# Transformer layer with layernorm, causal attention and a gated feed-forward network

A Trainium2 kernel in Tile, and a series of changes to it. Each change is traced through the code, then its result is given.

The kernel handles 4096 tokens in eight blocks of 512. Generators interleave the Q, K and V projections, row maxima, exponentials, value products and two feed-forward slots, and `in_order` keeps the Tensor engine in code order. After two blocks PSUM holds one two-bank tile `f`, five one-bank tiles `s`, and `opsum`; score and maximum matmuls work on 64-row halves, and `products2`, unless `whole`, fills the two banks of `f` from opposite row halves and then swaps them. Tile places the semaphores between engines, while `products2` orders each swap by a Sync dependency on `guard`, the name of a Vector or Scalar instruction that reads a later matmul. Float32r high and low parts carry the precision, and a runtime check of the feed-forward weights selects a plain float32 path if rounding changed any of them.

## The inputs

The reference program's inputs, by name, type and shape:

~~~text
L0_attn_x: float32 [1, 4096, 256]
L0_attn_gamma: float32 [256]
L0_attn_beta: float32 [256]
L0_attn_w_qkv: float32 [768, 256]
L0_ffn_w1_w: float32 [1024, 256]
L0_ffn_w1_s: float32 [1024]
L0_ffn_w2_w: float32 [1024, 256]
L0_ffn_w2_s: float32 [1024]
L0_ffn_h1_w: float32 [1024, 1024]
L0_ffn_h1_s: float32 [1024]
L0_ffn_h2_w: float32 [1024, 1024]
L0_ffn_h2_s: float32 [1024]
L0_ffn_w3_w: float32 [256, 1024]
L0_ffn_w3_s: float32 [256]
~~~

## The kernel

This version passes the check below.

~~~python
from contextlib import ExitStack, contextmanager
import concourse.bass as bass
import concourse.tile as tile
from concourse import mybir
from concourse.masks import make_identity
F32 = mybir.dt.float32
FR = mybir.dt.float32r
AF = mybir.ActivationFunctionType
ALU = mybir.AluOpType
AX = mybir.AxisListType
PSUM = bass.MemoryType.PSUM
DRAM = bass.MemoryType.DRAM
N, E, H, D = 4096, 256, 16, 16
HID = 1024
HALF = 512
EPS = 1e-5
P = 128
B = 512
KH = P // 2
NB = N // B
NQ = H // 4
KR = 50
QB = 4
EXTRA = 5.0
HOLD = 5
BACK = 0.06
PB = 7
SLOTS = 2
LAG = 3
MOST = 3
SLACK = 2.0
ORDER = (0, 1, 3, 4, 5, 6, 7, 2)
FIRST = 2
MM = 0.233
TRANSPOSE = 0.14
BLOCK = 84.0
NEG = -3e38
WEIGHTS = (("w1T", 2, HID), ("w2T", 2, HID), ("h1T", 8, HID), ("h2T", 8, HID), ("w3T", 8, E))
def tokens(ap):
    return ap.rearrange("(t p) e -> p t e", p=P)
class Layer:
    def __init__(self, tc, a):
        self.tc, self.nc, self.a = tc, tc.nc, a
        self.last = {}
    def pool(self, ctx, name, bufs=1, **kw):
        return ctx.enter_context(self.tc.tile_pool(name=name, bufs=bufs, reuse_waits="tile", **kw))
    def after(self, inst, name, kind=mybir.DependencyClass.NoSync):
        self.tc.add_manual_dep(
            inst, name, mybir.DependencyInfo(kind, mybir.DependencyReason.DATA), reason="in order"
        )
    @contextmanager
    def in_order(self, *engines):
        block = self.nc.cur_bb.bb
        start = len(block.instructions)
        yield
        last = {}
        for i in block.instructions[start:]:
            if i.engine in engines:
                if i.engine in last:
                    self.after(i, last[i.engine])
                last[i.engine] = i.name
    def chain(self, key):
        inst = self.nc.cur_bb.bb.instructions[-1]
        if key in self.last:
            self.after(inst, self.last[key])
        self.last[key] = inst.name
    def duo(self):
        return self.ps.tile([P, 2, B], F32, name="f", tag="f", bufs=4 if self.plain else 1)
    def single(self):
        if self.plain:
            return self.duo()[:, 0]
        return self.ps.tile([P, B], F32, name="s", tag="s", bufs=5)
    def free(self):
        while self.clock < self.taken and not self.plain:
            yield None, True
    def products2(self, outs, ops, cost, whole=False, again=False):
        n = len(ops[0])
        if self.plain or whole:
            i = 0
            for out, op in zip(outs, ops):
                for j, (w, x) in enumerate(op):
                    self.nc.tensor.matmul(out, w, x, start=j == 0, stop=j == n - 1)
                    i += 1
                    if i % 8 == 0 or i == 2 * n:
                        yield cost * ((i - 1) % 8 + 1), True
            return
        for turn in range(2):
            self.midway = turn == 1 or again
            while (turn or again) and (self.guard is None or self.apart < 3):
                yield None, True
            for j in range(n):
                for e in range(2):
                    rows = slice(P // 2 * e, P // 2 * (e + 1))
                    w, x = ops[e ^ turn][j]
                    self.nc.tensor.matmul(
                        outs[e ^ turn], w[rows], x[rows], start=turn == j == 0, stop=turn == 1 and j == n - 1
                    )
                    if (turn or again) and not j and not e:
                        self.after(self.nc.cur_bb.bb.instructions[-1], self.guard, mybir.DependencyClass.Sync)
                self.guard = None
                self.midway = turn == 0 or j < n - 1
                yield cost, j == n - 1
    def run(self):
        tc, nc, a = self.tc, self.nc, self.a
        with ExitStack() as ctx:
            dram = self.pool(ctx, "dram", space=DRAM)
            cst = self.pool(ctx, "cst")
            self.small = self.pool(ctx, "small", 4)
            self.qaug = [dram.tile([H, 48, B], F32, name=f"qaug{b}") for b in range(NB)]
            self.kaug = [dram.tile([H, KR, B], F32, name=f"kaug{b}") for b in range(NB)]
            self.vaug = [dram.tile([NQ, P, 4, 4, D + 1], F32, name=f"vaug{b}") for b in range(NB)]
            self.attn = [dram.tile([B, E], F32, name=f"attn{b}") for b in range(NB)]
            self.ident = cst.tile([P, P], F32, name="ident")
            make_identity(nc, self.ident)
            self.mhalf = cst.tile([P, 4], F32, name="mhalf")
            nc.gpsimd.memset(self.mhalf, -0.5)
            self.wbad = cst.tile([P, 22], F32, name="wbad")
            self.wseq = (
                [("glu", g, 0) for g in range(4)]
                + [(n, g, k) for n in ("h1T", "h2T") for g in range(4) for k in range(2)]
                + [("w3T", 0, k) for k in range(2)]
            )
            self.sc = {}
            for n in ("w1_s", "w2_s", "h1_s", "h2_s"):
                self.sc[n] = cst.tile([P, 8], F32, name=n)
            self.w1_half = cst.tile([P, 8], F32, name="w1_half")
            self.s3 = cst.tile([P, E], F32, name="s3")
            with ExitStack() as fctx, self.in_order(mybir.EngineType.PE):
                self.layer(fctx)
            bad = self.verdict(cst)
            with tc.If(bad > 0), ExitStack() as gctx:
                self.general(gctx)
    def scales(self):
        for n, t in self.sc.items():
            self.nc.sync.dma_start(t, self.a[n].rearrange("(c p) -> p c", p=P))
        self.nc.gpsimd.tensor_scalar(self.w1_half, self.sc["w1_s"], 0.5, None, ALU.mult)
        s3 = self.a["w3_s"].rearrange("(o f) -> o f", o=1)
        self.nc.sync.dma_start(self.s3, s3.broadcast_to([P, E]))
    def layernorm(self, dst, src):
        nc, small = self.nc, self.small
        mv = small.tile([P, 4, 2], F32, name="mv")
        for t in range(4):
            st = small.tile([P, 6], F32, name="st")
            nc.vector.bn_stats(st, src[:, t])
            nc.vector.bn_aggr(mv[:, t], st)
        ve = small.tile([P, 4], F32, name="ve")
        nc.gpsimd.tensor_scalar(ve, mv[:, :, 1], EPS, None, ALU.add)
        rs = small.tile([P, 4], F32, name="rs")
        nc.gpsimd.tensor_tensor(rs, ve, self.mhalf, ALU.pow)
        mr = small.tile([P, 4], F32, name="mr")
        nc.vector.scalar_tensor_tensor(mr, mv[:, :, 0], -1.0, rs, ALU.mult, ALU.mult)
        for t in range(4):
            nc.scalar.activation(dst[:, t], src[:, t], AF.Identity, bias=mr[:, t : t + 1], scale=rs[:, t : t + 1])
    def projections(self, ctx):
        nc, a = self.nc, self.a
        one = self.pool(ctx, "p1", side="right")
        wk = self.pool(ctx, "pw", 2, side="right")
        def norm(b):
            xb = wk.tile([P, 4, E], F32, name="xb")
            nc.sync.dma_start(xb, tokens(a["x"][b * B : (b + 1) * B]))
            self.layernorm(xb, xb)
            return xb
        def front(b, xb):
            xn = wk.tile([P, 2, B], F32, name="xn", bufs=1)
            for c in range(2):
                tp = self.single()
                for t in range(4):
                    nc.tensor.transpose(tp[:, t * P : (t + 1) * P], xb[:, t, c * P : (c + 1) * P], self.ident)
                nc.scalar.activation(
                    xn[:, c], tp, AF.Identity, bias=bet[:, c : c + 1], scale=gam[:, c : c + 1]
                )
                yield 4 * TRANSPOSE, True
            xh = wk.tile([P, 2, B], FR, name="xh")
            nc.vector.tensor_copy(xh, xn)
            xl = wk.tile([P, 2, B], FR, name="xl")
            nc.vector.tensor_tensor(xl, xn, xh.bitcast(F32), ALU.subtract)
            parts[b] = xh, xl
        w = one.tile([P, 2, 3 * E], F32, name="wqkv")
        nc.scalar.dma_start(w, a["wqkvT"].rearrange("(k p) f -> p k f", p=P))
        gam = one.tile([P, 2], F32, name="gam")
        nc.scalar.dma_start(gam, a["gamma"].rearrange("(c p) -> p c", p=P))
        bet = one.tile([P, 2], F32, name="bet")
        nc.scalar.dma_start(bet, a["beta"].rearrange("(c p) -> p c", p=P))
        parts = {}
        with self.tc.high_priority():
            xb = norm(0)
            yield from front(0, xb)
        xb = norm(1)
        wh = one.tile([P, 2, 3 * E], FR, name="wh")
        nc.vector.tensor_copy(wh, w)
        wl = one.tile([P, 2, 3 * E], FR, name="wl")
        nc.vector.tensor_tensor(wl, w, wh.bitcast(F32), ALU.subtract)
        ones = one.tile([32, B], F32, name="ones")
        nc.gpsimd.memset(ones, 1.0)
        vst = [one.tile([P, NQ, 4, 4, D + 1], F32, name=f"vst{i}") for i in range(2)]
        for v in vst:
            nc.gpsimd.memset(v, 1.0)
        for b in range(NB):
            xh, xl = parts.pop(b)
            prods = [(wh, xh, c) for c in range(2)] + [(wl, xh, c) for c in range(2)] + [(wh, xl, c) for c in range(2)]
            for off, dst, order in ((E, self.kaug, (0, 0, 1)), (0, self.qaug, (0, 1, 0))):
                yield from self.free()
                kp = self.duo()
                yield from self.products2(
                    [kp[:, T] for T in range(2)],
                    [[(wp[:, c, off + T * P : off + (T + 1) * P], xp[:, c]) for wp, xp, c in prods] for T in range(2)],
                    MM,
                )
                self.taken = self.clock + 4
                kh = wk.tile([P, 2, B], FR, name="kh")
                nc.scalar.copy(kh, kp)
                kl = wk.tile([P, 2, B], FR, name="kl")
                nc.vector.tensor_tensor(kl, kp, kh.bitcast(F32), ALU.subtract)
                for g, i in enumerate(order):
                    for T in range(2):
                        (nc.scalar if b == 0 and i == 0 else nc.sync).dma_start(
                            dst[b][8 * T : 8 * T + 8, 16 * g : 16 * g + 16, :], (kh, kl)[i][:, T].bitcast(F32)
                        )
                if dst is self.kaug:
                    nc.sync.dma_start(self.kaug[b][:, 48:KR, :], ones)
                    if b + 1 < NB:
                        yield from front(b + 1, xb)
                        if b + 2 < NB:
                            xb = norm(b + 2)
            v = vst[b % 2]
            yield from self.free()
            vps = self.duo().rearrange("p u (t e) -> p (u t) e", e=E)
            for t in range(2):
                yield from self.products2(
                    [vps[:, u] for u in (t, t + 2)],
                    [[(xp[:, c, u * P : (u + 1) * P], wp[:, c, 2 * E :]) for wp, xp, c in prods] for u in (t, t + 2)],
                    MM / 2, again=t == 1,
                )
            self.taken = self.clock + 3
            for t in range(4):
                nc.scalar.copy(v[:, :, t, :, 0:D], vps[:, t].rearrange("p (q h d) -> p q h d", q=NQ, d=D))
            nc.sync.dma_start(
                self.vaug[b].rearrange("q p t h d -> p q (t h d)"), v.rearrange("p q t h d -> p q (t h d)")
            )
            self.projected = b
            if self.plain:
                yield 0.0, True
    def layer(self, ctx):
        nc = self.nc
        actx, pctx, fctx = ExitStack(), ExitStack(), ctx
        ctx = actx
        one = self.pool(ctx, "a1")
        small = self.pool(ctx, "as", 3)
        mk = self.pool(ctx, "mk", 2)
        sk = self.pool(ctx, "sk", 2)
        qp = self.pool(ctx, "qp", QB)
        pp = self.pool(ctx, "pp", PB)
        wk = self.pool(ctx, "aw", 2)
        sctx = ExitStack()
        self.ps = self.pool(sctx, "sps", space=PSUM)
        self.plain = True
        self.guard = None
        self.apart = 0
        self.midway = False
        self.taken = 0
        self.projected = -1
        self.clock = 0
        self.hold = 0
        self.tail = False
        self.ahead = 0.0
        finished = set()
        queue = list(ORDER[:-1])
        slots = [None] * SLOTS
        turn = 0
        project = self.projections(pctx)
        def piece():
            nonlocal project, turn
            if project:
                for x in project:
                    return x
                project = None
                pctx.close()
                self.feed_pools(fctx)
            for _ in range(SLOTS):
                if not slots[turn] and queue and queue[0] in finished:
                    slots[turn] = self.feed(queue.pop(0), turn)
                if slots[turn]:
                    x = next(slots[turn], None)
                    if x is None:
                        slots[turn] = None
                    elif x[0] is not None or self.midway:
                        return x
                turn = (turn + 1) % SLOTS
            return None, True
        while self.projected < FIRST - 1:
            piece()
        sctx.close()
        ps = self.ps = self.pool(ctx, "aps", space=PSUM)
        self.plain = False
        pick_f = wk.tile([P, 2, P], F32, name="ao")
        nc.gpsimd.memset(pick_f, 0.0)
        tri_f = wk.tile([P, P], F32, name="ao")
        nc.gpsimd.memset(tri_f, NEG)
        for e in range(2):
            rows = slice(KH * e, KH * (e + 1))
            for i in range(2):
                nc.vector.tensor_copy(
                    pick_f[rows, i, KH * i : KH * (i + 1)], self.ident[rows, KH * e : KH * (e + 1)]
                )
            nc.gpsimd.memset(tri_f[rows, 0:KH], 0.0)
            nc.gpsimd.affine_select(
                out=tri_f[rows, 0:KH], in_=tri_f[rows, 0:KH], compare_op=ALU.is_ge, fill=NEG, base=0,
                pattern=[[-1, KH]], channel_multiplier=1,
            )
        pick = one.tile([P, 2, P], FR, name="pick")
        nc.vector.tensor_copy(pick, pick_f)
        tri = one.tile([P, P], FR, name="tri")
        nc.vector.tensor_copy(tri, tri_f)
        opsum = ps.tile([P, B], F32, name="opsum")
        nc.vector.memset(opsum, 0.0)
        self.scales()
        steps = [(qb, qd) for qb in ORDER for qd in range(NQ)]
        order = {
            "m": [(qb, qd, kb) for qb, qd in steps for kb in range(qb + 1)],
            "s": [(qb, qd, kb) for qb, qd in steps for kb in [qb] + list(range(qb))],
        }
        loaded, tiles = {"m": 0, "s": 0}, {}
        def fetch(kind, key):
            seq = order[kind]
            j = seq.index(key)
            while loaded[kind] < min(j + 2, len(seq)) and seq[loaded[kind]][2] <= self.projected:
                qb, qd, kb = nxt = seq[loaded[kind]]
                kt = (mk if kind == "m" else sk).tile([P, 2, B], FR, name=kind + "k")
                for e in range(2):
                    hs = slice(4 * qd + e, 4 * qd + 4, 2)
                    nc.sync.dma_start(
                        kt[KH * e : KH * e + KR].bitcast(F32), self.kaug[kb][hs].rearrange("r p t -> p r t")
                    )
                vt = None
                if kind == "s":
                    vt = sk.tile([P, 4, 4, D + 1], F32, name="vk")
                    nc.sync.dma_start(
                        vt.rearrange("p t h d -> p (t h d)"), self.vaug[kb][qd].rearrange("p t h d -> p (t h d)")
                    )
                tiles[kind, nxt] = kt, vt
                loaded[kind] += 1
            return tiles[kind, key]
        qtile = {}
        def row_max(qb, qd):
            nonlocal wa
            qt = qtile[qb, qd] = qp.tile([P, 2, B], FR, name="qt")
            for e in range(2):
                hs = slice(4 * qd + e, 4 * qd + 4, 2)
                nc.sync.dma_start(
                    qt[KH * e : KH * e + 48].bitcast(F32), self.qaug[qb][hs].rearrange("r p t -> p r t")
                )
            mp = small.tile([P, 2, 2, 4, NB], F32, name="mp")
            nc.gpsimd.memset(mp, NEG)
            for kb in range(qb + 1):
                kt, _ = fetch("m", (qb, qd, kb))
                for t in range(4):
                    k1 = (t + 1) * P if kb == qb else B
                    for r in range(2):
                        def half(e, kb=kb, kt=kt, t=t, k1=k1, r=r):
                            m = self.single()
                            rows = slice(KH * e, KH * e + 48)
                            whole = slice(KH * e, KH * (e + 1))
                            todo = [(m[:, :k1], qt[rows, r, t * P : (t + 1) * P], kt[rows, r, :k1])]
                            if kb == qb:
                                todo += [(m[:, k1 - P + KH * i : k1], pick[whole, i], tri[whole, : P - KH * i]) for i in range(2)]
                            def finish():
                                x = nc.vector.tensor_reduce(mp[:, r, e, t, kb : kb + 1], m[:, :k1], AX.X, ALU.max)
                                return x.ins.name
                            return todo, finish
                        yield half
                        wa += k1 / (2 * B)
            mx = small.tile([P, 2, 2, 4], F32, name="mx")
            nc.vector.tensor_reduce(mx.rearrange("p e r t -> p r e t"), mp, AX.X, ALU.max)
            def rows():
                tr = self.single()
                nc.tensor.transpose(tr[:16, :P], mx.rearrange("p e r t -> p (e r t)"), self.ident)
                nm = small.tile([16, P], F32, name="nm", bufs=2)
                nc.scalar.mul(nm, tr[:16, :P], -1.0)
                hl = small.tile([16, 2, P], FR, name="hl", bufs=2)
                nc.scalar.mul(hl[:, 0], tr[:16, :P], -1.0)
                nc.vector.tensor_tensor(hl[:, 1], nm, hl[:, 0].bitcast(F32), ALU.subtract)
                for e in range(2):
                    for g in range(2):
                        r0 = KH * e + 48 + g
                        nc.sync.dma_start(
                            qt[r0 : r0 + 1].bitcast(F32).rearrange("o r (t q) -> o (r t) q", q=P),
                            hl[8 * e : 8 * e + 8, g].bitcast(F32),
                        )
            late.append([self.clock + 5, rows])
        def scores(qb, qd, kb, t, *ends_of):
            qt = qtile[qb, qd]
            kt, _ = fetch("s", (qb, qd, kb))
            lo = t * P if kb == qb else 0
            pt, done = [], []
            for r in range(2):
                p = pp.tile([P, 2, B], F32, name="p")
                pt.append(p)
                def half(e, r=r, p=p):
                    s = self.single()
                    rows = slice(KH * e, KH * e + KR)
                    def finish():
                        nonlocal left
                        x = nc.scalar.activation(p[:, e, lo:], s[:, lo:], AF.Exp, scale=0.25).ins.name
                        self.chain("table")
                        done.append(e)
                        if len(done) % 2:
                            return x
                        if kb == qb:
                            nc.gpsimd.affine_select(
                                out=p[:, :, lo : lo + P], in_=p[:, :, lo : lo + P], compare_op=ALU.is_ge,
                                fill=0.0, base=0, pattern=[[0, 2], [1, P]], channel_multiplier=-1,
                            )
                        if len(done) == 4:
                            left -= 1
                            pending.append((self.clock, qb, qd, kb, t, *ends_of, pt))
                        return x
                    return [(s[:, lo:], kt[rows, r, t * P : (t + 1) * P], qt[rows, r, lo:])], finish
                yield half
        def product(qb, qd, kb, t, first, last, pt):
            lo = t * P if kb == qb else 0
            _, vt = tiles["s", (qb, qd, kb)]
            for j in range(4):
                nc.tensor.matmul(
                    opsum[32 * j : 32 * j + D + 1, lo:], vt[:, t, j], pt[j // 2][:, j % 2, lo:],
                    start=first, stop=last,
                )
            if not last:
                return
            osb = wk.tile([P, B], F32, name="osb", bufs=1)
            nc.scalar.copy(osb, opsum)
            def divide():
                tr = self.single()
                for t in range(4):
                    nc.tensor.transpose(tr[:, t * P : (t + 1) * P], osb[:, t * P : (t + 1) * P], self.ident)
                trv = tr.rearrange("p (t j c) -> p t j c", j=4, c=32)
                rl = small.tile([P, 4, 4], F32, name="rl")
                nc.vector.reciprocal(rl, trv[:, :, :, D])
                ao = wk.tile([P, 4, 4, D], F32, name="ao")
                nc.vector.tensor_tensor(ao, trv[:, :, :, 0:D], rl.unsqueeze(3).to_broadcast([P, 4, 4, D]), ALU.mult)
                nc.sync.dma_start(
                    tokens(self.attn[qb][:, qd * 64 : (qd + 1) * 64]), ao.rearrange("p t j d -> p t (j d)")
                )
                if qd == NQ - 1:
                    finished.add(qb)
            late.append([self.clock + 6, divide])
        late = []
        begun, now, wa, wb = 0, 0, 0.0, 0.0
        size = [4 * qb + 2.5 for qb, _ in steps]
        left = sum(4 * (qb + 1) for qb, _ in steps)
        ends = 4 * (steps[-1][0] + 1) * NQ
        whole = left - sum(4 * (qb + 1) for qb, _ in steps[: NQ * FIRST])
        self.done = 0.0
        lead = 0.0
        pending = []
        def ahead():
            nonlocal begun
            for s in steps:
                while self.projected < s[0]:
                    if piece()[0] is None:
                        self.clock += 1
                        apart()
                yield from row_max(*s)
                begun += 1
        def behind():
            nonlocal now, wb, lead
            for i, (qb, qd) in enumerate(steps):
                now = i
                grow = size[i + 1] - size[i] if i + 1 < len(steps) else 0
                extra = min(EXTRA, 0.8 * size[i])
                lead = size[i] + extra
                yield False
                units = [(kb, t) for kb in [qb] + list(range(qb)) for t in range(4)]
                for n, u in enumerate(units):
                    lead = size[i] + grow * n / len(units) + extra
                    for half in scores(qb, qd, *u, n == 0, n + 1 == len(units)):
                        yield half
                        wb += (4 - u[1]) / 8 if u[0] == qb else 0.5
                        self.ahead = max(0.0, self.ahead - BACK)
        def products(n):
            for _ in range(n):
                _, *x = pending.pop(0)
                product(*x)
                if x[5]:
                    break
        def apart():
            def half(e):
                m = self.single()
                def finish():
                    x = small.tile([P, 1], F32, name="apart")
                    return nc.vector.tensor_reduce(x, m[:, :P], AX.X, ALU.max).ins.name
                return [(m[:, :P], pick[KH * e : KH * e + KH, 0], tri[KH * e : KH * e + KH])], finish
            slot(half, half)
        def slot(*halves):
            x = None
            jobs = [h(e) for e, h in enumerate(halves)]
            for n in range(max(len(todo) for todo, _ in jobs)):
                for todo, _ in jobs:
                    if n < len(todo):
                        nc.tensor.matmul(*todo[n], start=n == 0, stop=n == len(todo) - 1)
            for _, finish in jobs:
                x = finish() or x
            self.clock += 1
            if self.guard is None:
                self.guard = x
                self.apart = 0
            else:
                self.apart += 1
        def between(n=MOST):
            if sum(x[0] + LAG <= self.clock for x in pending) >= 2:
                products(2)
                self.apart += 3
                return hang(0)
            if not project:
                part = 1 - max(0, left - ends) / (whole - ends)
                owed = max(0.0, part) * (NB - 1 - (left > ends)) * BLOCK + SLACK - self.done
                n = min(n, int(owed / MM))
            while n > 0:
                x, stop = piece()
                if x is None or stop:
                    break
                n -= 1
            return hang(8)
        def hang(over):
            n = 0
            for x in list(late):
                if self.clock >= x[0] + (over if x[1].__name__ == "divide" else 0):
                    late.remove(x)
                    x[1]()
                    n += 1
            return n
        maxima, exps = ahead(), behind()
        next(exps)
        starting, more = True, True
        while more:
            can_m = begun < min(now + QB - 1, len(steps))
            can_s = self.hold == 0 or not can_m
            if starting:
                can_s = can_s and begun > now and not any(f.__name__ == "rows" for _, f in late)
            short = wb + lead + self.ahead - wa
            mj = sj = None
            if can_m and (short > -2 or not can_s):
                mj = next(maxima, None)
                self.hold = max(0, self.hold - 1)
            if can_s and (short < 2 or mj is None):
                if 2 * len(pending) + 2 > PB:
                    products(1)
                    self.apart += 3
                sj = next(exps, None)
                more = sj is not None
                starting = sj is False
            if mj and sj:
                slot(mj, sj)
                between()
                slot(sj, mj)
            elif mj or sj:
                slot(mj or sj, mj or sj)
            elif starting and more:
                self.clock += 1
            else:
                continue
            between()
        while pending:
            products(1)
            self.apart += 3
            while not piece()[1]:
                pass
        self.clock += 99
        while late:
            late.pop(0)[1]()
        while queue or any(slots):
            self.clock += 1
            if piece()[0] is None and self.midway:
                apart()
        actx.close()
        self.tail = self.plain = True
        self.tacts = self.pool(fctx, "ta", 4)
        self.traw = self.pool(fctx, "tr", 2)
        self.tps = self.pool(fctx, "tps", 8, space=PSUM)
        for _ in self.feed(ORDER[-1], 0):
            pass
    def feed_pools(self, ctx):
        self.fw = [self.pool(ctx, f"fw{i}", 3, side="right") for i in range(SLOTS)]
        self.fa = self.pool(ctx, "fa", 4, side="right")
        self.fk = self.pool(ctx, "fk", side="right")
        self.ft = self.pool(ctx, "ft", 2, side="right")
        self.wtiles = [[], []]
    def weights(self, slot, n):
        while len(self.wtiles[slot]) < min(n, len(self.wseq)):
            wt = self.fw[slot].tile([P, 4, 256], FR, name="wt")
            for dst, src in self.sources(len(self.wtiles[slot]), wt):
                self.nc.gpsimd.dma_start(dst, src)
            self.wtiles[slot].append(wt)
        return self.wtiles[slot]
    def start(self, b, slot):
        nc, fk = self.nc, self.fk
        x1 = fk.tile([P, 4, E], F32, name=f"x1{slot}")
        nc.sync.dma_start(x1, tokens(self.a["x"][b * B : (b + 1) * B]))
        at = fk.tile([P, 4, E], F32, name="at")
        nc.sync.dma_start(at, tokens(self.attn[b]))
        nc.gpsimd.tensor_tensor(at, x1, at, ALU.add)
        self.layernorm(x1, at)
        return x1
    def sources(self, j, wt):
        n, g, k = self.wseq[j]
        cols = slice(256 * g, 256 * (g + 1))
        view = lambda name: self.a[name].rearrange("(k p) c -> p k c", p=P)
        if n == "glu":
            return [(wt[:, 2 * i : 2 * i + 2], view(("w1T", "w2T")[i])[:, :, cols]) for i in range(2)]
        return [(wt, view(n)[:, 4 * k : 4 * k + 4, cols])]
    def inspect(self, j, wt):
        nc = self.nc
        raw = self.traw.tile([P, 4, 256], F32, name="raw")
        for dst, src in self.sources(j, raw):
            nc.sync.dma_start(dst, src)
        nc.vector.scalar_tensor_tensor(
            raw, raw, 1.0, wt.bitcast(F32), ALU.mult, ALU.not_equal, accum_out=self.wbad[:, j : j + 1]
        )
    def feed(self, b, slot):
        nc, a, sc, fk, ft = self.nc, self.a, self.sc, self.fk, self.ft
        self.wtiles[slot] = []
        def two():
            if self.tail:
                return [self.tps.tile([P, B], F32, name="bank") for _ in range(2)]
            f = self.duo()
            return [f[:, i] for i in range(2)]
        def run(*x, **kw):
            for c, stop in self.products2(*x, **kw):
                self.done += c or 0.0
                yield c, stop
        def spent(c, stop=False):
            self.done += c
            return c, stop
        def pause(n):
            until = self.clock + n
            while self.clock < until and not self.tail:
                yield None, True
        def split(src, hi, lo):
            eng = nc.vector if self.tail else nc.gpsimd
            eng.tensor_copy(hi, src)
            eng.tensor_tensor(lo, src, hi.bitcast(F32), ALU.subtract)
        def pair(pool=None):
            return [(pool or self.fa).tile([P, 4, B], FR, name=f"act{slot}") for _ in range(2)]
        x1 = self.start(b, slot)
        self.weights(slot, 2)
        yield from pause(16)
        xh = fk.tile([P, 2, B], FR, name="xh")
        xl = fk.tile([P, 2, B], FR, name="xl")
        for c in range(2):
            tp = self.tps.tile([P, B], F32, name="bank") if self.tail else self.single()
            for t in range(4):
                nc.tensor.transpose(tp[:, t * P : (t + 1) * P], x1[:, t, c * P : (c + 1) * P], self.ident)
            nc.scalar.copy(xh[:, c], tp)
            nc.vector.tensor_tensor(xl[:, c], tp, xh[:, c].bitcast(F32), ALU.subtract)
            yield spent(4 * TRANSPOSE, True)
        yield from pause(4)
        h = []
        for c in range(8):
            if c % 4 == 0:
                h.append(pair())
            wt = self.weights(slot, c // 2 + 2)[c // 2]
            cols = slice(P * (c % 2), P * (c % 2) + P)
            yield from self.free()
            s, v = two()
            yield from run(
                (s, v), [[(wt[:, 2 * i + k, cols], x[:, k]) for k in range(2) for x in (xh, xl)] for i in range(2)], MM, True
            )
            self.taken = self.clock + 3
            u = ft.tile([P, B], F32, name="u", bufs=1)
            nc.scalar.activation(u, s, AF.Identity, scale=self.w1_half[:, c : c + 1])
            w = ft.tile([P, B], F32, name="v", bufs=1)
            nc.vector.tensor_scalar(w, v, sc["w2_s"][:, c : c + 1], None, ALU.mult)
            th = ft.tile([P, B], F32, name="th")
            nc.scalar.activation(th, u, AF.Tanh)
            nc.vector.scalar_tensor_tensor(th, th, 1.0, u, ALU.add, ALU.mult)
            (nc.vector if self.tail else nc.gpsimd).tensor_tensor(th, th, w, ALU.mult)
            split(th, *(x[:, c % 4] for x in h[-1]))
            if self.tail and c % 2:
                self.inspect(c // 2, wt)
        yield from pause(6)
        for j, sn in ((4, "h1_s"), (12, "h2_s")):
            parts, h = h, []
            if not self.tail:
                raw = [self.fa.tile([P, 2, B], F32, name=f"raw{i}", bufs=1) for i in range(4)]
            for d in range(4):
                g = j + 2 * d
                wts = self.weights(slot, g + 3)[g : g + 2]
                yield from self.free()
                outs = two()
                ops = [
                    [
                        (wts[k // 4][:, k % 4, P * i : P * (i + 1)], x[:, k % 4])
                        for k in range(8)
                        for x in parts[k // 4]
                    ]
                    for i in range(2)
                ]
                yield from run(outs, ops, MM)
                self.taken = self.clock + 3
                if self.tail:
                    for k in range(2):
                        self.inspect(g + k, wts[k])
                    if d % 2 == 0:
                        h.append(pair(self.tacts if j == 4 else None))
                for i, s in enumerate(outs):
                    c = 2 * d + i
                    scale = sc[sn][:, c : c + 1]
                    if self.tail:
                        th = ft.tile([P, B], F32, name="th")
                        nc.scalar.activation(th, s, AF.Gelu, scale=scale)
                        split(th, *(x[:, c % 4] for x in h[-1]))
                    elif i == 0:
                        nc.scalar.activation(raw[d][:, i], s, AF.Identity, scale=scale)
                    else:
                        nc.vector.tensor_scalar(raw[d][:, i], s, scale, None, ALU.mult)
            if not self.tail:
                for r in raw:
                    nc.scalar.activation(r, r, AF.Gelu)
                    self.chain("table")
                self.hold = HOLD
                self.ahead += HOLD / 2
                h = [pair(), pair()]
                for c in range(8):
                    split(raw[c // 2][:, c % 2], *(x[:, c % 4] for x in h[c // 4]))
                self.weights(slot, g + 5)
            yield from pause(32)
        ys = fk.tile([P, 4, E], F32, name="at")
        wts = self.weights(slot, 22)[20:]
        yield from self.free()
        yps = [y.rearrange("p (t e) -> p t e", e=E) for y in two()]
        for t in range(2):
            yield from run(
                [yp[:, t] for yp in yps],
                [
                    [
                        (x[:, k % 4, (2 * u + t) * P : (2 * u + t + 1) * P], wts[k // 4][:, k % 4])
                        for k in range(8)
                        for x in h[k // 4]
                    ]
                    for u in range(2)
                ],
                MM / 2, again=t == 1,
            )
        self.taken = self.clock + 4
        for u, yp in enumerate(yps):
            nc.vector.tensor_tensor(
                ys[:, 2 * u : 2 * u + 2], yp, self.s3.unsqueeze(1).to_broadcast([P, 2, E]), ALU.mult
            )
        if self.tail:
            for k in range(2):
                self.inspect(20 + k, wts[k])
        nc.gpsimd.tensor_tensor(ys, ys, x1, ALU.add)
        self.layernorm(ys, ys)
        nc.sync.dma_start(tokens(a["out"][b * B : (b + 1) * B]), ys)
    def general(self, ctx):
        nc, a, sc = self.nc, self.a, self.sc
        fk = self.fk = self.pool(ctx, "fkg")
        fw = self.pool(ctx, "fwg")
        hp = self.pool(ctx, "hpg", 16)
        tmp = self.pool(ctx, "tmpg", 3)
        ps = self.pool(ctx, "fpsg", 8, space=PSUM)
        w = []
        for name, kc, cols in WEIGHTS:
            w.append(fw.tile([P, kc, cols], F32, name=name))
            nc.sync.dma_start(w[-1], a[name].rearrange("(k p) c -> p k c", p=P))
        w1, w2, h1, h2, w3 = w
        bank = lambda: ps.tile([P, B], F32, name="bank")
        def product(wt, c, parts):
            out = bank()
            for k, v in enumerate(parts):
                nc.tensor.matmul(out, wt[:, k, c * P : (c + 1) * P], v, start=k == 0, stop=k == len(parts) - 1)
            return out
        for b in range(NB):
            x1 = self.start(b, 0)
            xt = fk.tile([P, 2, B], F32, name="xt")
            for c in range(2):
                tp = bank()
                for t in range(4):
                    nc.tensor.transpose(tp[:, t * P : (t + 1) * P], x1[:, t, c * P : (c + 1) * P], self.ident)
                nc.scalar.copy(xt[:, c], tp)
            xs = [xt[:, k] for k in range(2)]
            h = []
            for c in range(8):
                s1, s2 = product(w1, c, xs), product(w2, c, xs)
                g = tmp.tile([P, B], F32, name="g")
                nc.scalar.activation(g, s1, AF.Silu, scale=sc["w1_s"][:, c : c + 1])
                h.append(hp.tile([P, B], F32, name="h"))
                nc.vector.scalar_tensor_tensor(h[-1], s2, sc["w2_s"][:, c : c + 1], g, ALU.mult, ALU.mult)
            for wt, sn in ((h1, "h1_s"), (h2, "h2_s")):
                parts, h = h, []
                for c in range(8):
                    s = product(wt, c, parts)
                    h.append(hp.tile([P, B], F32, name="h"))
                    nc.scalar.activation(h[-1], s, AF.Gelu, scale=sc[sn][:, c : c + 1])
            ys = fk.tile([P, 4, E], F32, name="ys")
            for u in range(2):
                yp = bank().rearrange("p (t e) -> p t e", e=E)
                for t in range(2):
                    q = (2 * u + t) * P
                    for k, v in enumerate(h):
                        nc.tensor.matmul(yp[:, t], v[:, q : q + P], w3[:, k], start=k == 0, stop=k == len(h) - 1)
                nc.vector.tensor_tensor(
                    ys[:, 2 * u : 2 * u + 2], yp, self.s3.unsqueeze(1).to_broadcast([P, 2, E]), ALU.mult
                )
            nc.gpsimd.tensor_tensor(ys, ys, x1, ALU.add)
            self.layernorm(ys, ys)
            nc.sync.dma_start(tokens(a["out"][b * B : (b + 1) * B]), ys)
    def verdict(self, cst):
        nc = self.nc
        with ExitStack() as ctx:
            ps = self.pool(ctx, "vps", space=PSUM)
            bad = cst.tile([P, 1], F32, name="bad")
            nc.vector.tensor_reduce(bad, self.wbad, AX.X, ALU.add)
            one = cst.tile([P, 1], F32, name="one")
            nc.vector.memset(one, 1.0)
            tot = ps.tile([1, 1], F32, name="tot")
            nc.tensor.matmul(tot, bad, one, start=True, stop=True)
            cnt = cst.tile([1, 1], mybir.dt.int32, name="cnt")
            nc.vector.tensor_scalar(cnt, tot, 0.0, None, ALU.not_equal)
        return nc.values_load(cnt[0:1, 0:1], min_val=0, max_val=1)
_S = ["w1_s", "w2_s", "h1_s", "h2_s", "w3_s"]
_W = {"w1T": "L0_ffn_w1_w", "w2T": "L0_ffn_w2_w", "h1T": "L0_ffn_h1_w", "h2T": "L0_ffn_h2_w", "w3T": "L0_ffn_w3_w"}
def kernel(**inputs):
    import numpy as np
    import concourse.bacc as bacc
    from concourse.bass_utils import run_bass_kernel_spmd as run
    given = {k: np.asarray(v) for k, v in inputs.items()}
    arrays = {
        "x": given["L0_attn_x"].reshape(N, E),
        "gamma": given["L0_attn_gamma"],
        "beta": given["L0_attn_beta"],
        "wqkvT": given["L0_attn_w_qkv"].T,
    }
    for n, k in _W.items():
        arrays[n] = given[k].T
    for n in _S:
        arrays[n] = given["L0_ffn_" + n]
    arrays = {k + "_in": np.ascontiguousarray(v) for k, v in arrays.items()}
    nc = bacc.Bacc("TRN2", target_bir_lowering=False, num_devices=1)
    aps = {
        k[:-3]: nc.dram_tensor(k, v.shape, mybir.dt.from_np(v.dtype), kind="ExternalInput").ap()
        for k, v in arrays.items()
    }
    aps["out"] = nc.dram_tensor("out", (N, E), F32, kind="ExternalOutput").ap()
    with tile.TileContext(nc) as tc:
        Layer(tc, aps).run()
    r = run(nc, [arrays], core_ids=[0])
    return r.results[0]["out"].reshape(1, N, E)
~~~

## The check

Each version is built for the chip and then run in the instruction-level simulator with its race detector on. The run must end, and the outputs must be finite and agree with the reference within bounds. A version can fail by a data race (a PSUM bank conflict among them), a semaphore race, a deadlock, NaN or inf, wrong values, a read of memory that it has not written, or a refusal by the build. The simulator fills memory that was never written with NaN and refuses most reads of bytes that still belong to an earlier tile. Tile gives a tile its slot at its first write; tiles of one tag take their slots in the order in which the code first writes them, while other ready work may be reordered; a deadlock over slots is found when the kernel is built.

## Change 1, to the kernel above

~~~diff
--- before.py
+++ after.py
@@ -29,7 +29,7 @@
 LAG = 3
 MOST = 3
 SLACK = 2.0
-ORDER = (0, 1, 3, 4, 5, 6, 7, 2)
+ORDER = (0, 1, 2, 4, 5, 6, 7, 3)
 FIRST = 2
 MM = 0.233
 TRANSPOSE = 0.14
@@ -544,7 +544,7 @@
             if can_s and (short < 2 or mj is None):
                 if 2 * len(pending) + 2 > PB:
                     products(1)
-                    self.apart += 3
+                    self.apart = True
                 sj = next(exps, None)
                 more = sj is not None
                 starting = sj is False
@@ -561,7 +561,7 @@
             between()
         while pending:
             products(1)
-            self.apart += 3
+            self.apart = True
             while not piece()[1]:
                 pass
         self.clock += 99
@@ -722,7 +722,7 @@
                 for c in range(8):
                     split(raw[c // 2][:, c % 2], *(x[:, c % 4] for x in h[c // 4]))
                 self.weights(slot, g + 5)
-            yield from pause(32)
+            yield from pause(24)
         ys = fk.tile([P, 4, E], F32, name="at")
         wts = self.weights(slot, 22)[20:]
         yield from self.free()
~~~

The change swaps blocks 2 and 3 in `ORDER`, shortens a pause in `feed` from 32 to 24, and replaces two `self.apart += 3` with `self.apart = True`. Two things are to be checked: whether `products2` still reaches `self.apart >= 3` with a `guard` set wherever it waits, and whether every block in the new `ORDER` finds its `kaug`, `qaug`, `vaug` and `attn` data written before it is read.

`True` counts as 1, and each `slot` adds 1 once a `guard` is recorded, so two slots bring the count back to 3. The main loop assigns it only with three units pending and leaves two; a third unit needs four `finish` calls, at least two slots, so a waiting pass whose `guard` was recorded by then meets a `between` at 3 before the next assignment; one that grants it no piece leaves it to a later `between` or to the closing loop. While `ahead` waits for a projection, it calls `apart()` at every `None`. In the drain loop a wait yields `None, True`, which ends `while not piece()[1]`; the closing loop then calls `apart()` until 3. The guard itself is cleared after every pair and recorded by a later slot. By the Trainium skill's TensorE page matmuls complete in program order, so the Sync edge covers the earlier turn whatever the count.

`ahead` runs pieces until `self.projected` reaches `s[0]`, and `projected` is set after the block's `kaug`, `qaug` and `vaug` stores are traced. A step's scores need `begun > now` and no `rows` left in `late`. `divide` stores `attn` before `finished.add(qb)`, which `queue[0] in finished` awaits; block 3 is fed after `late` empties. All eight blocks find their data. The shorter pause falls after its layer's `split` calls, outside any `products2` pass.

Verdict: it passes the check.

Result: the version passed the check.

## Change 2, to the kernel above

~~~diff
--- before.py
+++ after.py
@@ -27,7 +27,7 @@
 PB = 7
 SLOTS = 2
 LAG = 3
-MOST = 3
+MOST = 4
 SLACK = 2.0
 ORDER = (0, 1, 3, 4, 5, 6, 7, 2)
 FIRST = 2
@@ -73,20 +73,18 @@
     def free(self):
         while self.clock < self.taken and not self.plain:
             yield None, True
-    def products2(self, outs, ops, cost, whole=False, again=False):
+    def products2(self, outs, ops, cost):
         n = len(ops[0])
-        if self.plain or whole:
-            i = 0
+        if self.plain:
             for out, op in zip(outs, ops):
                 for j, (w, x) in enumerate(op):
                     self.nc.tensor.matmul(out, w, x, start=j == 0, stop=j == n - 1)
-                    i += 1
-                    if i % 8 == 0 or i == 2 * n:
-                        yield cost * ((i - 1) % 8 + 1), True
+                    if j % 8 == 7 or j == n - 1:
+                        yield cost * (j % 8 + 1), j == n - 1
             return
         for turn in range(2):
-            self.midway = turn == 1 or again
-            while (turn or again) and (self.guard is None or self.apart < 3):
+            self.midway = turn == 1
+            while turn and (self.guard is None or self.apart < 3):
                 yield None, True
             for j in range(n):
                 for e in range(2):
@@ -95,7 +93,7 @@
                     self.nc.tensor.matmul(
                         outs[e ^ turn], w[rows], x[rows], start=turn == j == 0, stop=turn == 1 and j == n - 1
                     )
-                    if (turn or again) and not j and not e:
+                    if turn and not j and not e:
                         self.after(self.nc.cur_bb.bb.instructions[-1], self.guard, mybir.DependencyClass.Sync)
                 self.guard = None
                 self.midway = turn == 0 or j < n - 1
@@ -229,7 +227,7 @@
                 yield from self.products2(
                     [vps[:, u] for u in (t, t + 2)],
                     [[(xp[:, c, u * P : (u + 1) * P], wp[:, c, 2 * E :]) for wp, xp, c in prods] for u in (t, t + 2)],
-                    MM / 2, again=t == 1,
+                    MM / 2,
                 )
             self.taken = self.clock + 3
             for t in range(4):
@@ -623,8 +621,8 @@
                 return [self.tps.tile([P, B], F32, name="bank") for _ in range(2)]
             f = self.duo()
             return [f[:, i] for i in range(2)]
-        def run(*x, **kw):
-            for c, stop in self.products2(*x, **kw):
+        def run(*x):
+            for c, stop in self.products2(*x):
                 self.done += c or 0.0
                 yield c, stop
         def spent(c, stop=False):
@@ -662,7 +660,7 @@
             yield from self.free()
             s, v = two()
             yield from run(
-                (s, v), [[(wt[:, 2 * i + k, cols], x[:, k]) for k in range(2) for x in (xh, xl)] for i in range(2)], MM, True
+                (s, v), [[(wt[:, 2 * i + k, cols], x[:, k]) for k in range(2) for x in (xh, xl)] for i in range(2)], MM
             )
             self.taken = self.clock + 3
             u = ft.tile([P, B], F32, name="u", bufs=1)
@@ -738,7 +736,7 @@
                     ]
                     for u in range(2)
                 ],
-                MM / 2, again=t == 1,
+                MM / 2,
             )
         self.taken = self.clock + 4
         for u, yp in enumerate(yps):
~~~

The change drops the `whole` and `again` options of `products2`, so the GLU products run as two row halves and the second `t` pass starts unguarded, and raises `MOST` to 4. Two things are to be checked: whether matmuls of different row halves never overlap in one bank of `vps` or `yps` as `t` advances, and whether the GLU products keep the single `f` buffer until their sums are complete.

`vps` views one `f` tile as four groups of 256 columns, so `vps[:, 0]` and `vps[:, 1]` share its first bank. Turn 1 of `t` 0 ends with `e` = 1, which writes `vps[:, 0]` from rows 64 to 127. Turn 0 of `t` 1 opens with `e` = 0, which writes `vps[:, 1]` from rows 0 to 63. The Sync edge stands under `if turn and not j and not e`, false in turn 0, and `in_order` adds only NoSync edges. A slot traced in between takes two of five `s` banks, and its waits for them concern readers of older matmuls. The Trainium skill's PSUM page leaves it to software to keep different row tiles out of one bank; here nothing does.

The GLU sums are in order: `s` and `v` are separate banks, turn 1 waits for `guard`, and `midway` stays true from the first pair to the last, so one slot keeps `f`.

`yps` has the same gap as `vps`, but `piece` starts `feed` only once `project` is exhausted. Blocks 0 and 1 are `plain`, so the V products of block 2 collide first.

Verdict: it fails with a data race.

Result: the version failed with a data race.

~~~text
PsumBankConflict: PSUM bank conflict (core 0): PE WRITE(f_914) and the earlier PE WRITE(f_914) both use PSUM bank 6, partitions 0-31, and nothing orders them: the earlier instruction is PE instruction #374 and engine PE is only synchronized with PE instructions through #356. PSUM collision: two Tensor Engine matmuls from different row tiles (stationary operands at SBUF partitions 64 and 0, tiling mode 64x128) write the same PSUM bank quadrant (partitions 0-127 and 0-127) without ordering. The PE array runs different row tiles of one tiling mode concurrently; on trn2 this is NRT error 1004 (PSUM_COLLISION) at 4 or more fp32 columns per matmul and silently wrong sums at 1-2 columns. Order the two with a semaphore wait, or put them on different banks. (neuron-cc's scheduler fences such pairs, in a pass concourse does not run; Tile serializes the accesses to each PSUM bank.)
[cut]
~~~

## Change 3, to the kernel above

~~~diff
--- before.py
+++ after.py
@@ -29,7 +29,7 @@
 LAG = 3
 MOST = 3
 SLACK = 2.0
-ORDER = (0, 1, 3, 4, 5, 6, 7, 2)
+ORDER = (0, 1, 2, 4, 5, 6, 7, 3)
 FIRST = 2
 MM = 0.233
 TRANSPOSE = 0.14
@@ -513,7 +513,7 @@
             if not project:
                 part = 1 - max(0, left - ends) / (whole - ends)
                 owed = max(0.0, part) * (NB - 1 - (left > ends)) * BLOCK + SLACK - self.done
-                n = min(n, int(owed / MM))
+                n = min(n if owed < 20 else n + 2, int(owed / MM))
             while n > 0:
                 x, stop = piece()
                 if x is None or stop:
@@ -722,7 +722,7 @@
                 for c in range(8):
                     split(raw[c // 2][:, c % 2], *(x[:, c % 4] for x in h[c // 4]))
                 self.weights(slot, g + 5)
-            yield from pause(32)
+            yield from pause(24)
         ys = fk.tile([P, 4, E], F32, name="at")
         wts = self.weights(slot, 22)[20:]
         yield from self.free()
~~~

The change swaps blocks 2 and 3 in `ORDER`, lets `between` run two more pieces when `owed` is at least 20, and shortens a pause in `feed` from 32 to 24. Two things are to be checked: whether both feed slots still take the shared `at`, `raw` and `f` tiles in an order that always frees them, and whether `fetch` and `row_max` touch only blocks already covered by `self.projected`.

`piece` keeps `turn` while a generator yields a cost or `midway` is true, and moves on only after `None` or from an empty slot. Inside the `raw` loop that `None` comes from `free`, while `clock < taken`. In the same call the other slot sees the same clock, so its `free` yields `None` too and the turn comes back. Only its start, its two transposes and loads of its own weights can slip in, and they touch neither `raw` nor `f`. Where the transposes slip into the GLU loop instead, the new `xh` and `xl` wait for the old ones and hold at most two of five `s` banks, and the turn comes back in the same way until all GLU products are traced. So all four `raw` tiles have had their Gelu and `split` before a pause lets the other slot write them, and `f` is evacuated on the same slot's next resume. `at` is written and read without a yield, in `start` and at the output. The clock stands still inside the loop of `between`, so two more pieces or a pause of 24 change none of this.

`ahead` loops until `self.projected` reaches `s[0]`, and `row_max` reads only `kb` up to `qb`. `fetch` loads nothing beyond `projected`, and a step's scores start only when `begun > now`. Both stay within projected blocks under the new `ORDER`.

Verdict: it passes the check.

Result: the version passed the check.

## Change 4, on top of change 3

~~~diff
--- before.py
+++ after.py
@@ -229,7 +229,7 @@
                 yield from self.products2(
                     [vps[:, u] for u in (t, t + 2)],
                     [[(xp[:, c, u * P : (u + 1) * P], wp[:, c, 2 * E :]) for wp, xp, c in prods] for u in (t, t + 2)],
-                    MM / 2, again=t == 1,
+                    MM / 2,
                 )
             self.taken = self.clock + 3
             for t in range(4):
~~~

The change removes `again=t == 1` from the V products in `projections`, so the second `t` pass begins without waiting for `guard`, while the output product in `feed` keeps it. Two things are to be checked: whether the last row-half matmuls of `t` 0 and the first of `t` 1 cannot write one bank of `vps` together, and whether `guard` and `midway` hold correct values when the second pass begins.

Each V group is 256 columns wide, so `vps[:, 0]` and `vps[:, 1]` lie in the first bank of one `f` tile. With six products per pass, the last matmul of `t` 0 has `turn` 1, `j` 5, `e` 1: rows 64 to 127 into `vps[:, 0]`. The first of `t` 1 has `turn` 0, `j` 0, `e` 0: rows 0 to 63 into `vps[:, 1]`. Two row halves therefore write one bank in succession. `again` is now false and `turn` is 0, so neither the wait nor `self.after(..., mybir.DependencyClass.Sync)` applies. A slot between the passes takes two of five `s` banks; its waits for them concern readers of older matmuls, and `in_order` fixes only the issue order.

`guard` may well name a reader traced in that gap, but no matmul of turn 0 takes it, and the first pair sets it to `None`. `midway` does no harm, because `project` is the only generator that `piece` runs then. Blocks 0 and 1 are `plain`, so block 2 is the first whose V passes meet unordered in the bank of `f`.

Verdict: it fails with a data race.

Result: the version failed with a data race.

~~~text
PsumBankConflict: PSUM bank conflict (core 0): PE WRITE(f_914) and the earlier PE WRITE(f_914) both use PSUM bank 6, partitions 0-31, and nothing orders them: the earlier instruction is PE instruction #374 and engine PE is only synchronized with PE instructions through #354. PSUM collision: two Tensor Engine matmuls from different row tiles (stationary operands at SBUF partitions 64 and 0, tiling mode 64x128) write the same PSUM bank quadrant (partitions 0-127 and 0-127) without ordering. The PE array runs different row tiles of one tiling mode concurrently; on trn2 this is NRT error 1004 (PSUM_COLLISION) at 4 or more fp32 columns per matmul and silently wrong sums at 1-2 columns. Order the two with a semaphore wait, or put them on different banks. (neuron-cc's scheduler fences such pairs, in a pass concourse does not run; Tile serializes the accesses to each PSUM bank.)
[cut]
~~~

## Change 5, on top of change 1

~~~diff
--- before.py
+++ after.py
@@ -27,9 +27,9 @@
 PB = 7
 SLOTS = 2
 LAG = 3
-MOST = 3
+MOST = 4
 SLACK = 2.0
-ORDER = (0, 1, 2, 4, 5, 6, 7, 3)
+ORDER = (0, 1, 3, 4, 5, 6, 7, 2)
 FIRST = 2
 MM = 0.233
 TRANSPOSE = 0.14
@@ -44,9 +44,10 @@
         self.last = {}
     def pool(self, ctx, name, bufs=1, **kw):
         return ctx.enter_context(self.tc.tile_pool(name=name, bufs=bufs, reuse_waits="tile", **kw))
-    def after(self, inst, name, kind=mybir.DependencyClass.NoSync):
+    def after(self, inst, name):
         self.tc.add_manual_dep(
-            inst, name, mybir.DependencyInfo(kind, mybir.DependencyReason.DATA), reason="in order"
+            inst, name, mybir.DependencyInfo(mybir.DependencyClass.NoSync, mybir.DependencyReason.DATA),
+            reason="in order",
         )
     @contextmanager
     def in_order(self, *engines):
@@ -73,20 +74,18 @@
     def free(self):
         while self.clock < self.taken and not self.plain:
             yield None, True
-    def products2(self, outs, ops, cost, whole=False, again=False):
+    def products2(self, outs, ops, cost):
         n = len(ops[0])
-        if self.plain or whole:
-            i = 0
+        if self.plain:
             for out, op in zip(outs, ops):
                 for j, (w, x) in enumerate(op):
                     self.nc.tensor.matmul(out, w, x, start=j == 0, stop=j == n - 1)
-                    i += 1
-                    if i % 8 == 0 or i == 2 * n:
-                        yield cost * ((i - 1) % 8 + 1), True
+                    if j % 8 == 7 or j == n - 1:
+                        yield cost * (j % 8 + 1), j == n - 1
             return
         for turn in range(2):
-            self.midway = turn == 1 or again
-            while (turn or again) and (self.guard is None or self.apart < 3):
+            self.midway = turn == 1
+            while turn and not self.apart:
                 yield None, True
             for j in range(n):
                 for e in range(2):
@@ -95,9 +94,7 @@
                     self.nc.tensor.matmul(
                         outs[e ^ turn], w[rows], x[rows], start=turn == j == 0, stop=turn == 1 and j == n - 1
                     )
-                    if (turn or again) and not j and not e:
-                        self.after(self.nc.cur_bb.bb.instructions[-1], self.guard, mybir.DependencyClass.Sync)
-                self.guard = None
+                self.apart = False
                 self.midway = turn == 0 or j < n - 1
                 yield cost, j == n - 1
     def run(self):
@@ -229,7 +226,7 @@
                 yield from self.products2(
                     [vps[:, u] for u in (t, t + 2)],
                     [[(xp[:, c, u * P : (u + 1) * P], wp[:, c, 2 * E :]) for wp, xp, c in prods] for u in (t, t + 2)],
-                    MM / 2, again=t == 1,
+                    MM / 2,
                 )
             self.taken = self.clock + 3
             for t in range(4):
@@ -413,7 +410,6 @@
                         if len(done) == 4:
                             left -= 1
                             pending.append((self.clock, qb, qd, kb, t, *ends_of, pt))
-                        return x
                     return [(s[:, lo:], kt[rows, r, t * P : (t + 1) * P], qt[rows, r, lo:])], finish
                 yield half
         def product(qb, qd, kb, t, first, last, pt):
@@ -483,32 +479,24 @@
                 if x[5]:
                     break
         def apart():
-            def half(e):
-                m = self.single()
-                def finish():
-                    x = small.tile([P, 1], F32, name="apart")
-                    return nc.vector.tensor_reduce(x, m[:, :P], AX.X, ALU.max).ins.name
-                return [(m[:, :P], pick[KH * e : KH * e + KH, 0], tri[KH * e : KH * e + KH])], finish
-            slot(half, half)
+            for e, m in enumerate([self.single(), self.single()]):
+                whole = slice(KH * e, KH * (e + 1))
+                nc.tensor.matmul(m[:, :P], pick[whole, 0], tri[whole], start=True, stop=True)
+            self.apart = True
         def slot(*halves):
-            x = None
             jobs = [h(e) for e, h in enumerate(halves)]
             for n in range(max(len(todo) for todo, _ in jobs)):
                 for todo, _ in jobs:
                     if n < len(todo):
                         nc.tensor.matmul(*todo[n], start=n == 0, stop=n == len(todo) - 1)
             for _, finish in jobs:
-                x = finish() or x
+                finish()
             self.clock += 1
-            if self.guard is None:
-                self.guard = x
-                self.apart = 0
-            else:
-                self.apart += 1
+            self.apart = True
         def between(n=MOST):
             if sum(x[0] + LAG <= self.clock for x in pending) >= 2:
                 products(2)
-                self.apart += 3
+                self.apart = True
                 return hang(0)
             if not project:
                 part = 1 - max(0, left - ends) / (whole - ends)
@@ -569,7 +557,7 @@
             late.pop(0)[1]()
         while queue or any(slots):
             self.clock += 1
-            if piece()[0] is None and self.midway:
+            if piece()[0] is None and not self.apart:
                 apart()
         actx.close()
         self.tail = self.plain = True
@@ -623,8 +611,8 @@
                 return [self.tps.tile([P, B], F32, name="bank") for _ in range(2)]
             f = self.duo()
             return [f[:, i] for i in range(2)]
-        def run(*x, **kw):
-            for c, stop in self.products2(*x, **kw):
+        def run(*x):
+            for c, stop in self.products2(*x):
                 self.done += c or 0.0
                 yield c, stop
         def spent(c, stop=False):
@@ -662,7 +650,7 @@
             yield from self.free()
             s, v = two()
             yield from run(
-                (s, v), [[(wt[:, 2 * i + k, cols], x[:, k]) for k in range(2) for x in (xh, xl)] for i in range(2)], MM, True
+                (s, v), [[(wt[:, 2 * i + k, cols], x[:, k]) for k in range(2) for x in (xh, xl)] for i in range(2)], MM
             )
             self.taken = self.clock + 3
             u = ft.tile([P, B], F32, name="u", bufs=1)
@@ -722,7 +710,7 @@
                 for c in range(8):
                     split(raw[c // 2][:, c % 2], *(x[:, c % 4] for x in h[c // 4]))
                 self.weights(slot, g + 5)
-            yield from pause(24)
+            yield from pause(32)
         ys = fk.tile([P, 4, E], F32, name="at")
         wts = self.weights(slot, 22)[20:]
         yield from self.free()
@@ -738,7 +726,7 @@
                     ]
                     for u in range(2)
                 ],
-                MM / 2, again=t == 1,
+                MM / 2,
             )
         self.taken = self.clock + 4
         for u, yp in enumerate(yps):
~~~

The change restores the earlier `ORDER` and pause, sets `MOST` to 4, drops `whole` and `again`, and replaces the Sync dependency on `guard` with a boolean `apart` that slots, `apart()` and value products set. Two things are to be checked: whether issue order alone keeps opposite row halves from writing one bank together at the turn switch, and whether the second `t` pass into `vps` and `yps` is kept apart from the first.

In turn 0 rows 0 to 63 write `outs[0]` and rows 64 to 127 write `outs[1]`; turn 1 exchanges them. For K the last turn 0 matmul has `j` 5, `e` 1, and the first of turn 1 has `j` 0, `e` 0. Both write `kp[:, 1]`, the second bank of `f`, from opposite halves. `while turn and not self.apart` asks only that other work was traced between them, and `after` now adds only NoSync edges. The Trainium skill's TensorE page has matmuls in distinct row groups run concurrently, with starts and ends in program order; that does not make one end before the next starts. One slot satisfies `apart`: it takes two of five `s` banks and waits for readers of older matmuls, so no wait covers the last turn 0 write.

The second `t` pass into `vps` or `yps` is open as well: it begins in turn 0, which has no condition at all, in the bank that the opposite half has just written. Blocks 0 and 1 are `plain`, and K precedes V, so block 2's K products race first.

Verdict: it fails with a data race.

Result: the version failed with a data race.

~~~text
PsumBankConflict: PSUM bank conflict (core 0): PE WRITE(f_533) and the earlier PE WRITE(f_533) both use PSUM bank 7, partitions 0-31, and nothing orders them: the earlier instruction is PE instruction #156 and engine PE is only synchronized with PE instructions through #137. PSUM collision: two Tensor Engine matmuls from different row tiles (stationary operands at SBUF partitions 64 and 0, tiling mode 64x128) write the same PSUM bank quadrant (partitions 0-127 and 0-127) without ordering. The PE array runs different row tiles of one tiling mode concurrently; on trn2 this is NRT error 1004 (PSUM_COLLISION) at 4 or more fp32 columns per matmul and silently wrong sums at 1-2 columns. Order the two with a semaphore wait, or put them on different banks. (neuron-cc's scheduler fences such pairs, in a pass concourse does not run; Tile serializes the accesses to each PSUM bank.)
[cut]
~~~

## Change 6, to the kernel above

~~~diff
--- before.py
+++ after.py
@@ -508,7 +508,7 @@
         def between(n=MOST):
             if sum(x[0] + LAG <= self.clock for x in pending) >= 2:
                 products(2)
-                self.apart += 3
+                self.apart += 2
                 return hang(0)
             if not project:
                 part = 1 - max(0, left - ends) / (whole - ends)
@@ -544,7 +544,7 @@
             if can_s and (short < 2 or mj is None):
                 if 2 * len(pending) + 2 > PB:
                     products(1)
-                    self.apart += 3
+                    self.apart += 1
                 sj = next(exps, None)
                 more = sj is not None
                 starting = sj is False
@@ -561,7 +561,7 @@
             between()
         while pending:
             products(1)
-            self.apart += 3
+            self.apart += 1
             while not piece()[1]:
                 pass
         self.clock += 99
~~~

The change lowers what `products` calls add to `self.apart`: 2 instead of 3 in `between`, and 1 instead of 3 in the main loop and the drain loop over `pending`. Two things are to be checked: whether every wait in `products2` for `self.apart >= 3` still ends, the drain loop included, and whether the second turn's first matmul still follows a `guard` recorded after the first turn's matmuls.

`slot` sets `self.apart = 0` when it records a `guard` and adds 1 on every later call until that guard is cleared; nothing lowers the count while that guard stands. Three further slots therefore reach 3 even if no `products` call adds anything. While `ahead` waits for a projection, every `None` from `piece` calls `apart()`, which is a slot. In the drain loop a waiting pass yields `None, True`, so `while not piece()[1]` stops and `pending` shrinks by one each trip. The closing loop calls `apart()` whenever a piece gives `None` with `midway` true, so a pass left waiting there gets its guard and its three slots.

`self.guard = None` follows every pair, so a guard seen at the turn switch was recorded by a slot traced after the first turn's last pair. It names a Vector or Scalar instruction that reads a matmul of that slot. Matmuls complete in program order, so that reader's completion covers the earlier pair, and the `DependencyClass.Sync` edge makes the second turn's first matmul wait for it. The count only lengthens the delay; it carries no ordering.

Verdict: it passes the check.

Result: the version passed the check.
